# A change to a kernel

A Trainium2 kernel in raw Bass. Each change is traced through the code before it is run; then its result is given, and at the end why.

## The inputs

From the reference program:

~~~python
kernel_name = 'mk_gnn_resnorm_d1_gnn_r8_04a72b'
_drawn_inputs = setup_inputs
def setup_inputs(seed: int=0):
    np.random.seed(seed)
    _w = jnp.asarray
    def _rec_inputs():
        import jax
        import jax.numpy as jnp
        _gk = jax.random.key(seed)
        x = -0.0008691 + 1 * jax.random.normal(jax.random.fold_in(_gk, 1), (6250, 128), jnp.float32)
        _s = jax.random.randint(jax.random.fold_in(_gk, 2), (100000,), 0, 6250, jnp.int32)
        _d = jax.random.randint(jax.random.fold_in(_gk, 3), (100000,), 0, 6250, jnp.int32)
        _loop = jnp.arange(6250, dtype=jnp.int32)
        src = jnp.concatenate([_s, _d, _loop])
        dst = jnp.concatenate([_d, _s, _loop])
        _o = jnp.argsort(dst, stable=True)
        src = src[_o]
        dst = dst[_o]
        return (x, src, dst)
    x, src, dst = _rec_inputs()
    def _L0_gnn_setup():
        import jax, jax.numpy as jnp
        import numpy as np
        N_NODES = 1250
        N_EDGES = 80000
        IN_CH = 128
        OUT_CH = 128
        key = jax.random.key(seed)
        k1, k2, k3, k4 = jax.random.split(key, 4)
        x = jax.random.normal(k1, (N_NODES, IN_CH), dtype=jnp.float32)
        edge_index = jax.random.randint(k2, (2, N_EDGES), 0, N_NODES, dtype=jnp.int64)
        bound = 1.0 / np.sqrt(2 * IN_CH)
        W = jax.random.uniform(k3, (OUT_CH, 2 * IN_CH), dtype=jnp.float32, minval=-bound, maxval=bound)
        b = jax.random.uniform(k4, (OUT_CH,), dtype=jnp.float32, minval=-bound, maxval=bound)
        return {'x': x, 'W': W, 'b': b, 'edge_index': edge_index}
    _L0_gnn_all = _L0_gnn_setup()
    _L0_gnn_in = {k: v for k, v in _L0_gnn_all.items() if k in ('W', 'b')}
    del _L0_gnn_all
    return {'x': x, 'src': src, 'dst': dst, 'L0_gnn_W': _L0_gnn_in['W'], 'L0_gnn_b': _L0_gnn_in['b']}
def setup_inputs(seed=0):
    import zlib
    import numpy as np
    out = dict(_drawn_inputs(seed))
    spreads = {}
    factors = {}
    for name, (base, spread) in spreads.items():
        noise = np.random.default_rng([zlib.crc32(name.encode()), seed]).standard_normal(out[name].shape)
        drawn = base * np.exp(spread * noise) if base else spread * noise
        out[name] = jnp.asarray(drawn.astype(out[name].dtype))
    for name, factor in factors.items():
        out[name] = (out[name] * factor).astype(out[name].dtype)
    return out
~~~

## The kernel

This version passes the check below. Parts that the changes do not touch are left out, as marked.

~~~python
from contextlib import ExitStack
import concourse.bass as bass
from concourse import mybir
P = 128
F32 = mybir.dt.float32
BF16 = mybir.dt.bfloat16
I32 = mybir.dt.int32
I16 = mybir.dt.int16
ALU = mybir.AluOpType
ACT = mybir.ActivationFunctionType
AX_X = mybir.AxisListType.X
F32_MAX = 3.4028234663852886e38
ROUND = 12582912.0
FAR = float(1 << 20)
EPS = 1e-5
def largest_divisor(n, most):
    return max(d for d in range(1, most + 1) if n % d == 0)
def build(nc, x, src, dst, W, b, out):
    N, D = x.shape
    E, = src.shape
    HI = largest_divisor(N, P - 1)
    LO = N // HI
    EDGE_COLS = -(-E // P)
    LAST_COLS = E - (P - 1) * EDGE_COLS
    U = largest_divisor(EDGE_COLS // 2, 16)
    GU = U - 1
    BLOCKS = EDGE_COLS // U
    PAIRS = BLOCKS // 2
    PICKED = BLOCKS - 2
    assert PAIRS * 2 * U == EDGE_COLS and 0 < LAST_COLS <= EDGE_COLS and D == P
    HISTORY_ROWS = P * EDGE_COLS
    LOWEST_ROW = HISTORY_ROWS
    SPARE_ROW = HISTORY_ROWS + 1
    GROUP = 4
    GROUPS = -(-LO // GROUP)
    CHUNK_GROUPS = [0, 2, 5, 8, 11, GROUPS]
    CHUNKS = len(CHUNK_GROUPS) - 1
    CHUNK_LO = [min(g * GROUP, LO) for g in CHUNK_GROUPS]
    HOTS = 5
    HOT_LO = LO // HOTS
    HALF = P // 2
    WARM_UP = 24
    TAIL = 4
    HI_SPLIT = [(0, HI // 16 * 16), (HI // 16 * 16, HI)]
    EDGE_SPLIT = [(0, 112), (112, P - 1)]
    EDGE_LOADS = 2 * len(EDGE_SPLIT) + 5
    table = nc.dram_tensor("table", [N, D], F32, kind="Internal").ap()
    history = nc.dram_tensor("history", [SPARE_ROW + P, D], F32, kind="Internal").ap()
# ... lines 49 to 52 left out
    with ExitStack() as ctx:
        def sb(name, shape, dt=F32):
            return ctx.enter_context(nc.sbuf_tensor(name, shape, dt))
        def ps(name, shape):
            return ctx.enter_context(nc.psum_tensor(name, shape, F32))
        def sem(name):
            return ctx.enter_context(nc.semaphore(name))
# ... lines 60 to 65 left out
        M = sb("M", [P, LO, D])
# ... lines 67 to 74 left out
        before = sb("before", [P, P])
# ... lines 76 to 80 left out
        node = sb("node", [P, LO, HALF], I16)
        src_sb = sb("src_sb", [P, EDGE_COLS], I32)
        dst_f = sb("dst_f", [P, EDGE_COLS + 2])
        dst_i = dst_f[:, :].bitcast(I32)
        change = sb("change", [P, EDGE_COLS + 1])
        work = sb("work", [P, EDGE_COLS])
        col_i = work[:, :].bitcast(I32)
        hi_bf = sb("hi_bf", [P, EDGE_COLS], BF16)
        lo_bf = sb("lo_bf", [P, EDGE_COLS], BF16)
        stage = [sb(f"stage{i}", [P, U], I32) for i in range(2)]
# ... lines 91 to 96 left out
        hot_src = sb("hot_src", [P, 2, LO, P], BF16)
        slow_B = M[:, :, :].rearrange("p l d -> p (l d)")[:, 0:N]
        slow_max = hot_src[:, :, :, :].rearrange("p s l e -> p (s l e)").bitcast(F32)[:, 0:N]
        SLOW_HI = [(h, min(h + 512 // LO, HI)) for h in range(0, HI, 512 // LO)]
# ... lines 101 to 107 left out
        end_idx = sb("end_idx", [P, LO], I32)
        nonempty = sb("nonempty", [P, LO])
        ones_lo = sb("ones_lo", [P, LO])
        flags = sb("flags", [P, 2])
        caps = sb("caps", [P, 2])
        full_bc = sb("full_bc", [P, P])
        full_capT = sb("full_capT", [P, P])
        first_end = sb("first_end", [P, 1])
        has_end = sb("has_end", [P, 1])
        falls = sb("falls", [P, 1])
        ones_col = sb("ones_col", [P, 1])
        unsorted_i = sb("unsorted_i", [1, 1], I32)
        base_i = sb("base_i", [P, 2], I32)
        base_f = sb("base_f", [P, 2])
        fix_from = sb("fix_from", [P, 1])
# ... lines 123 to 143 left out
        s_const = sem("s_const")
# ... lines 145 to 148 left out
        s_edges = sem("s_edges")
        s_node_i = sem("s_node_i")
        s_node = sem("s_node")
        s_dst = sem("s_dst")
        s_change = sem("s_change")
        s_zeros = sem("s_zeros")
        s_wdiff = sem("s_wdiff")
        s_order = sem("s_order")
        s_porder = sem("s_porder")
        s_unsorted = sem("s_unsorted")
        s_slow_pB = sem("s_slow_pB")
# ... lines 160 to 175 left out
        s_dve = sem("s_dve")
        s_lowest = sem("s_lowest")
        s_lowest_out = sem("s_lowest_out")
        s_fullbc = sem("s_fullbc")
# ... lines 180 to 185 left out
        s_hot = sem("s_hot")
# ... lines 187 to 189 left out
        s_src_row = sem("s_src_row")
        s_hot_src = sem("s_hot_src")
        s_picked = sem("s_picked")
# ... lines 193 to 213 left out
        LAST = (BLOCKS - 1) % 2
        def group_lo(g):
            return g * GROUP, min((g + 1) * GROUP, LO)
        def chunk_of(g):
            return max(c for c in range(CHUNKS) if CHUNK_GROUPS[c] <= g)
        @block.sync
        def _(sp):
            sp.dma_start(w_sb[:, :], W).then_inc(s_w, 16)
            def load_x(c, done):
                for h0, h1 in HI_SPLIT:
                    sp.dma_start(x_sb[h0:h1, CHUNK_LO[c]:CHUNK_LO[c + 1], :],
                                 x_rows[h0:h1, CHUNK_LO[c] * D:CHUNK_LO[c + 1] * D]).then_inc(done, 16)
            for c in range(CHUNKS):
                load_x(c, s_x[c])
            sp.wait_ge(s_edges_clear, 3)
            dst_main = dst[0:(P - 1) * EDGE_COLS].rearrange("(p k) -> p k", k=EDGE_COLS)
            dst_next = dst[EDGE_COLS:EDGE_COLS * P - EDGE_COLS].rearrange("(p k) -> p k", k=EDGE_COLS)
            for p0, p1 in EDGE_SPLIT:
                sp.dma_start(dst_i[p0:p1, 1:EDGE_COLS + 1], dst_main[p0:p1, :]).then_inc(s_edges, 16)
            sp.dma_start(dst_i[P - 1:P, 1:LAST_COLS + 1],
                         dst[(P - 1) * EDGE_COLS:E].rearrange("(a k) -> a k", a=1)).then_inc(s_edges, 16)
            sp.dma_start(dst_i[1:P, 0:1], dst_main[0:P - 1, EDGE_COLS - 1:EDGE_COLS],
                         allow_slow_non_contiguous=True).then_inc(s_edges, 16)
            sp.dma_start(dst_i[0:P - 2, EDGE_COLS + 1:EDGE_COLS + 2], dst_next[:, 0:1],
                         allow_slow_non_contiguous=True).then_inc(s_edges, 16)
            sp.dma_start(dst_i[P - 2:P - 1, EDGE_COLS + 1:EDGE_COLS + 2],
                         dst[(P - 1) * EDGE_COLS:(P - 1) * EDGE_COLS + 1].rearrange("(a k) -> a k", a=1)
                         ).then_inc(s_edges, 16)
            src_main = src[0:(P - 1) * EDGE_COLS].rearrange("(p k) -> p k", k=EDGE_COLS)
            for p0, p1 in EDGE_SPLIT:
                sp.dma_start(src_sb[p0:p1, :], src_main[p0:p1, :]).then_inc(s_edges, 16)
            sp.dma_start(src_sb[P - 1:P, 0:LAST_COLS],
                         src[(P - 1) * EDGE_COLS:E].rearrange("(a k) -> a k", a=1)).then_inc(s_edges, 16)
            for c in range(CHUNKS):
                sp.wait_ge(s_B, CHUNK_GROUPS[c + 1])
                for h0, h1 in HI_SPLIT:
                    sp.dma_start(table_rows[h0:h1, CHUNK_LO[c] * D:CHUNK_LO[c + 1] * D],
                                 M[h0:h1, CHUNK_LO[c]:CHUNK_LO[c + 1], :]).then_inc(s_table[c], 16)
            for k in range(GROUP):
                sp.dma_start(b_row[0:1, k * D:(k + 1) * D], b.rearrange("(a d) -> a d", a=1)).then_inc(s_w, 16)
            sp.wait_ge(s_lowest, 1)
            sp.dma_start(history[LOWEST_ROW:LOWEST_ROW + 1, :], lowest[0:1, :]).then_inc(s_lowest_out, 16)
            def write_history(j, par, u0=0, u1=U):
                sp.wait_ge(s_steps, j * U + u1)
                sp.dma_start(history_cols[:, bass.ds(j * (U * D) + u0 * D, (u1 - u0) * D)],
                             running[par][:, u0:u1, :].rearrange("p u d -> p (u d)")
                             ).then_inc(s_history[par], 16)
            with sp.Fori(0, PAIRS - 1) as i:
                for par in range(2):
                    write_history(i * 2 + par, par)
            write_history(BLOCKS - 2, 0)
            write_history(BLOCKS - 1, 1, 0, 2 * TAIL)
            write_history(BLOCKS - 1, 1, 2 * TAIL, U)
            sp.wait_ge(s_picked, PICKED)
            sp.wait_ge(s_fix_read, 16)
            for c in range(CHUNKS):
                load_x(c, s_x_again[c])
            for g in range(GROUPS):
                l0, l1 = group_lo(g)
                sp.wait_ge(s_normed, l1)
                for h0, h1 in HI_SPLIT:
                    sp.dma_start(out_rows[h0:h1, l0 * D:l1 * D], M[h0:h1, l0:l1, :]).then_inc(s_out, 16)
            sp.wait_ge(s_out, 16 * len(HI_SPLIT) * GROUPS)
        @block.gpsimd
        def _(pool):
            pool.memset(ident[:, :], 0.0).then_inc(s_const, 1)
            pool.memset(before[:, :], 0.0).then_inc(s_const, 1)
            pool.memset(dst_i[:, LAST_COLS + 1:EDGE_COLS + 2], N).then_inc(s_edges_clear, 1)
            pool.memset(dst_i[:, 0:1], -1).then_inc(s_edges_clear, 1)
            pool.memset(src_sb[:, LAST_COLS:EDGE_COLS], 0).then_inc(s_edges_clear, 1)
            pool.wait_ge(s_const, 2)
            pool.affine_select(out=ident[:, :], in_=ident[:, :], compare_op=ALU.not_equal, fill=1.0,
                               base=0, pattern=[[-1, P]], channel_multiplier=1).then_inc(s_const, 1)
            pool.affine_select(out=before[:, :], in_=before[:, :], compare_op=ALU.is_ge, fill=1.0,
                               base=0, pattern=[[-1, P]], channel_multiplier=1).then_inc(s_const, 1)
            pool.iota(digit_i[:, :], pattern=[[1, P]], base=0, channel_multiplier=0).then_inc(s_const, 1)
            pool.iota(col_i, pattern=[[1, EDGE_COLS]], base=0, channel_multiplier=0).then_inc(s_const, 1)
            pool.iota(base_i[:, 0:1], pattern=[[0, 1]], base=0, channel_multiplier=EDGE_COLS).then_inc(s_const, 1)
            pool.iota(base_i[:, 1:2], pattern=[[0, 1]], base=SPARE_ROW, channel_multiplier=1
                      ).then_inc(s_const, 1)
            pool.iota(node_i[:, :], pattern=[[1, LO]], base=0, channel_multiplier=LO).then_inc(s_node_i, 1)
            pool.wait_ge(s_node_i, 1)
            pool.tensor_copy(node[:, :, :], node_i[:, :].unsqueeze(2).to_broadcast([P, LO, HALF])
                             ).then_inc(s_node, 1)
            pool.wait_ge(s_edges, 16 * EDGE_LOADS)
            pool.tensor_copy(dst_f[:, :], dst_i[:, :]).then_inc(s_dst, 1)
            for c in range(CHUNKS):
                pool.wait_ge(s_table[c], 16 * len(HI_SPLIT))
            def gather_row(par, u, landed):
                pool.indirect_dma_start(
                    out=rows[par][:, u, :], out_offset=None, in_=table[:, :],
                    in_offset=bass.IndirectOffsetOnAxis(ap=stage[par][:, u:u + 1], axis=0),
                ).then_inc(landed, 16)
            def clear_to_gather(j):
                pool.wait_ge(s_staged, j + 1)
                pool.wait_ge(s_steps, (j - 1) * U)
                pool.sem_inc(s_go, 1)
# ... lines 311 to 325 left out
            for par in range(2):
                pool.wait_ge(s_history[par], 16 * (PAIRS + par))
            pool.wait_ge(s_lowest_out, 16)
            pool.indirect_dma_start(
                out=fix_rows[:, :], out_offset=None, in_=history[0:HISTORY_ROWS, :],
                in_offset=bass.IndirectOffsetOnAxis(ap=fix_from_i[:, 0:1], axis=0)).then_inc(s_fix_read, 16)
            pool.wait_ge(s_fixed, 1)
            pool.indirect_dma_start(
                out=history[:, :], out_offset=bass.IndirectOffsetOnAxis(ap=fix_to_i[:, 0:1], axis=0),
                in_=fixed[:, :], in_offset=None).then_inc(s_fix_written, 16)
            pool.wait_ge(s_fix_written, 16)
            pool.wait_ge(s_ends, 1)
            pool.wait_ge(s_unsorted, 1)
            unsorted = pool.value_load(unsorted_i[0:1, 0:1], min_val=0, max_val=1)
            with pool.If(unsorted > 0):
                pool.wait_ge(s_slow_rows, GROUPS + 1)
                for h0, h1 in HI_SPLIT:
                    pool.dma_start(history[0:N, :].rearrange("(h l) d -> h (l d)", l=LO)[h0:h1, :],
# ... lines 344 to 352 left out
        @block.scalar
        def _(act):
            for g in range(GROUPS):
                l0, l1 = group_lo(g)
                act.wait_ge(s_pB, g + 1)
                act.copy(M[0:HI, l0:l1, :].rearrange("p l d -> p (l d)"),
                         p_B[g % 2][0:HI, 0:(l1 - l0) * D]).then_inc(s_B, 1)
            def stage_block(j, i, par, first):
                if not first:
                    act.wait_ge(s_rows[par], (i - 1) * (16 * GU) + 16 * U)
                act.copy(stage[par][:, :], src_sb[:, bass.ds(j * U, U)]).then_inc(s_staged, 1)
            def src_to_row(q, par):
                if isinstance(q, int) and q == 0:
                    pass
                else:
                    act.wait_ge(s_psrc, q)
                act.copy(src_wide[:, :], src_sb[:, bass.ds(q * U + (2 * U + GU), 1)].to_broadcast([P, P])
                         ).then_inc(s_wide, 1)
                act.wait_ge(s_psrc, q + 1)
                if not (isinstance(q, int) and q < 2):
                    act.wait_ge(s_hot_src, (q - 1) * HOTS)
                act.copy(src_row[par][:, :], p_src[:, 0:P]).then_inc(s_src_row, 1)
            act.wait_ge(s_edges, 16 * EDGE_LOADS)
            for par in range(2):
                stage_block(par, 0, par, True)
            act.wait_ge(s_pxT, GROUPS)
            act.wait_ge(s_B, GROUPS)
            for n in range(3):
                for c in range(CHUNKS):
                    l0, l1 = CHUNK_LO[c], CHUNK_LO[c + 1]
                    if n:
                        act.wait_ge(s_rest[n - 1], c + 1)
                    act.copy(parts[n][0:HI, l0:l1, :], M[0:HI, l0:l1, :]).then_inc(s_part[n], 1)
            for q in range(2):
                src_to_row(q, q)
            with act.Fori(1, PAIRS - 1) as i:
                for par in range(2):
                    stage_block(i * 2 + par, i, par, False)
                for par in range(2):
                    src_to_row(i * 2 + par, par)
            for par in range(2):
                stage_block(BLOCKS - 2 + par, PAIRS - 1, par, False)
            def scale_and_shift(g):
                l0, l1 = group_lo(g)
                act.wait_ge(s_shift, g + 1)
                for l in range(l0, l1):
                    act.activation(M[0:HI, l, :], x_sb[0:HI, l, :], ACT.Identity,
                                   scale=rstd[0:HI, l:l + 1], bias=shift[0:HI, l:l + 1]).then_inc(s_normed, 1)
            for g in range(GROUPS):
                l0, l1 = group_lo(g)
                w = (l1 - l0) * D
                act.wait_ge(s_sum, g + 1)
                if g >= 2:
                    act.wait_ge(s_finite, g - 1)
                act.activation(size[0:HI, g % 2, 0:w], M[0:HI, l0:l1, :].rearrange("p l d -> p (l d)"),
                               ACT.Abs).then_inc(s_size, 1)
                if g:
                    scale_and_shift(g - 1)
                act.wait_ge(s_var, g + 1)
                act.activation(std[0:HI, l0:l1], mean_var[0:HI, l0:l1, 1], ACT.Sqrt,
                               bias=eps[0:HI, 0:1]).then_inc(s_std, 1)
            scale_and_shift(GROUPS - 1)
        @block.tensor
        def _(pe):
            pe.wait_ge(s_zeros, 1)
            for _ in range(WARM_UP):
                pe.matmul(p_count[:, 0:P], zeros[:, :], zeros[:, :], start=True, stop=True)
            pe.wait_ge(s_const, 4)
            pe.wait_ge(s_wdiff, 1)
            pe.transpose(p_w[:, 0:D], w_sb[:, D:2 * D], ident[:, :]).then_inc(s_pw, 1)
            pe.transpose(p_w[:, D:2 * D], w_diff[:, :], ident[:, :]).then_inc(s_pw, 1)
            def transpose_x(g):
                l0, l1 = group_lo(g)
                pe.wait_ge(s_x[chunk_of(g)], 16 * len(HI_SPLIT))
                if g >= 2:
                    pe.wait_ge(s_xT, g - 1)
                for l in range(l0, l1):
                    mm = pe.transpose(p_xT[g % 2][:, (l - l0) * HI:(l - l0 + 1) * HI],
                                      x_sb[0:HI, l, :], ident[0:HI, 0:HI])
                mm.then_inc(s_pxT, 1)
            def project_B(g):
                l0, l1 = group_lo(g)
                pe.wait_ge(s_xT, g + 1)
                if g == 0:
                    pe.wait_ge(s_wT, 2)
                if g >= 2:
                    pe.wait_ge(s_B, g - 1)
                for l in range(l0, l1):
                    mm = pe.matmul(p_B[g % 2][0:HI, (l - l0) * D:(l - l0 + 1) * D], xT[:, l, :], w2T[:, :],
                                   start=True, stop=True)
                mm.then_inc(s_pB, 1)
            transpose_x(0)
            for g in range(GROUPS):
                if g + 1 < GROUPS:
                    transpose_x(g + 1)
                project_B(g)
            def turn_src(q):
                pe.wait_ge(s_wide, q + 1)
                if not (isinstance(q, int) and q == 0):
                    pe.wait_ge(s_src_row, q)
                pe.transpose(p_src[:, 0:P], src_wide[:, :], ident[:, :]).then_inc(s_psrc, 1)
            def pick_rows(q, par):
                if not (isinstance(q, int) and q < 2):
                    pe.wait_ge(s_steps, (q + 1) * U)
                for l in range(LO):
                    if l % HOT_LO == 0:
                        pe.wait_ge(s_hot_src, q * HOTS + (l // HOT_LO + 1))
                    for n in range(3):
                        mm = pe.matmul(p_picked[par][:, 0:D], hot_src[0:HI, par, l, :], parts[n][0:HI, l, :],
                                       start=(l == 0 and n == 0), stop=(l == LO - 1 and n == 2))
                mm.then_inc(s_picked, 1)
            def count_block(j, par):
                pe.wait_ge(s_hot, (j + 1) * 2)
                for u in range(U):
                    mm = pe.matmul(p_count[0:HI, 0:LO], hot_hi[par][:, u, :], hot_lo[par][:, u, :],
                                   start=False, stop=False, skip_group_check=True)
                mm.then_inc(s_counted, 1)
            pe.matmul(p_count[0:HI, 0:LO], zeros[:, 0:HI], zeros[:, 0:LO], start=True, stop=False,
                      skip_group_check=True)
            turn_src(0)
            turn_src(1)
            pe.wait_ge(s_part[2], CHUNKS)
            pick_rows(0, 0)
            turn_src(2)
            pick_rows(1, 1)
            for j in range(3):
                count_block(j, j % 2)
            def rows_and_counts(j, par):
                turn_src(j)
                count_block(j, par)
                pick_rows(j - 1, 1 - par)
            rows_and_counts(3, 1)
            with pe.Fori(2, PAIRS - 1) as i:
                for par in range(2):
                    rows_and_counts(i * 2 + par, par)
            pe.wait_ge(s_fullbc, 1)
            pe.transpose(p_small[:, 0:P], full_bc[:, :], ident[:, :]).then_inc(s_pfull, 1)
            count_block(BLOCKS - 2, 0)
            count_block(BLOCKS - 1, 1)
            pick_rows(PICKED - 1, 1)
            pe.wait_ge(s_order, 1)
            pe.matmul(p_order[0:1, 0:1], falls[:, 0:1], ones_col[:, 0:1],
                      start=True, stop=True).then_inc(s_porder, 1)
            pe.wait_ge(s_rowsum, 1)
            pe.matmul(p_small[0:HI, P:P + 1], before[0:HI, 0:HI], rowsum[0:HI, 0:1],
                      start=True, stop=True).then_inc(s_poffset, 1)
            pe.wait_ge(s_steps, EDGE_COLS)
            pe.transpose(p_carry[:, 0:P], running[LAST][:, U - 1, :], ident[:, :]).then_inc(s_pT, 1)
# ... lines 501 to 504 left out
            with pe.If(unsorted > 0):
                for c, (h0, h1) in enumerate(SLOW_HI):
                    if c >= 2:
                        pe.wait_ge(s_slow_B, c - 1)
                    pe.matmul(p_B[c % 2][:, 0:(h1 - h0) * LO], w2T[:, :],
                              xT[:, :, h0:h1].rearrange("c l h -> c h l"),
                              start=True, stop=True).then_inc(s_slow_pB, 1)
                pe.wait_ge(s_slow_edges, 1)
                for g in range(GROUPS):
# ... lines 514 to 520 left out
                    mm.then_inc(s_slow_turned, 1)
                pe.wait_ge(s_slow_rows, GROUPS)
            pe.wait_ge(s_w, 16 * (1 + GROUP))
            for g in range(GROUPS):
# ... lines 525 to 534 left out
        def _(dve):
            done = [0]
            def chain(ins):
                done[0] += 1
                ins.then_inc(s_dve, 1)
                dve.wait_ge(s_dve, done[0])
            dve.memset(zeros[:, :], 0.0).then_inc(s_zeros, 1)
            dve.memset(lowest[:, :], -F32_MAX).then_inc(s_lowest, 1)
# ... lines 543 to 549 left out
            dve.wait_ge(s_w, 16)
            dve.tensor_tensor(w_diff[:, :], w_sb[:, 0:D], w_sb[:, D:2 * D], ALU.subtract).then_inc(s_wdiff, 1)
            dve.wait_ge(s_pw, 2)
            dve.tensor_copy(w2T[:, :], p_w[:, 0:D]).then_inc(s_wT, 1)
            dve.tensor_copy(wdT[:, :], p_w[:, D:2 * D]).then_inc(s_wT, 1)
            for g in range(GROUPS):
                l0, l1 = group_lo(g)
                dve.wait_ge(s_pxT, g + 1)
                dve.tensor_copy(xT[:, l0:l1, :].rearrange("p l h -> p (l h)"),
                                p_xT[g % 2][:, 0:(l1 - l0) * HI]).then_inc(s_xT, 1)
            dve.wait_ge(s_dst, 1)
            dve.wait_ge(s_const, 8)
            chain(dve.tensor_tensor(change[:, :], dst_f[:, 1:EDGE_COLS + 2], dst_f[:, 0:EDGE_COLS + 1],
                                    ALU.not_equal))
            chain(dve.tensor_copy(work[:, :], col_i))
            dve.tensor_reduce(flags[:, 1:2], change[:, 0:EDGE_COLS], AX_X, ALU.max)
            chain(dve.scalar_tensor_tensor(out=work[:, :], in0=change[:, 1:EDGE_COLS + 1], scalar=-FAR,
                                           in1=work[:, :], op0=ALU.mult, op1=ALU.add))
            dve.tensor_reduce(first_end[:, :], work[:, :], AX_X, ALU.min)
            chain(dve.tensor_copy(flags[:, 0:1], change[:, 0:1]))
            chain(dve.memset(change[:, 0:1], 1.0))
            for t in (change, flags):
                o = caps if t is flags else change
                chain(dve.tensor_scalar(o[:, :], t[:, :], -2.0, 1.0, ALU.mult, ALU.add))
                chain(dve.tensor_scalar(o[:, :], o[:, :], F32_MAX, None, ALU.mult))
            dve.tensor_copy(full_bc[:, :], caps[:, 1:2].to_broadcast([P, P])).then_inc(s_fullbc, 1)
            def subtract_part(n):
                for c in range(CHUNKS):
                    l0, l1 = CHUNK_LO[c], CHUNK_LO[c + 1]
                    dve.wait_ge(s_part[n], c + 1)
                    if n == 0:
                        dve.wait_ge(s_table[c], 16 * len(HI_SPLIT))
                    dve.tensor_tensor(M[0:HI, l0:l1, :], M[0:HI, l0:l1, :], parts[n][0:HI, l0:l1, :],
                                      ALU.subtract).then_inc(s_rest[n], 1)
            def one_hot_src(q, par):
                dve.wait_ge(s_src_row, q + 1)
                if not (isinstance(q, int) and q < 2):
                    dve.wait_ge(s_picked, q - 1)
                row = src_row[par][:, :].rearrange("p (a e) -> p a e", e=HALF)
                for h in range(HOTS):
                    l0 = h * HOT_LO
                    dve.tensor_tensor(
                        hot_src[:, par, l0:l0 + HOT_LO, :].rearrange("p l (a e) -> p l a e", e=HALF),
                        row.unsqueeze(1).to_broadcast([P, HOT_LO, 2, HALF]),
                        node[:, l0:l0 + HOT_LO, :].unsqueeze(2).to_broadcast([P, HOT_LO, 2, HALF]),
                        ALU.is_equal).then_inc(s_hot_src, 1)
            def one_hots_dst(j, par):
                if not (isinstance(j, int) and j < 2):
                    dve.wait_ge(s_counted, j - 1)
                for hot, dig, width in ((hot_hi, hi_bf, HI), (hot_lo, lo_bf, LO)):
                    dve.tensor_tensor(hot[par][:, :, :],
                                      dig[:, bass.ds(j * U, U)].unsqueeze(2).to_broadcast([P, U, width]),
                                      digit[:, 0:width].unsqueeze(1).to_broadcast([P, U, width]),
                                      ALU.is_equal).then_inc(s_hot, 1)
            def fold(j, i, par, tail=False):
                first = isinstance(j, int) and j < 2
                if not tail:
                    dve.wait_ge(s_rows[par], i * (16 * GU) + 16 * U)
                if not first:
                    dve.wait_ge(s_history[par], i * 16)
                for u in range(U):
                    earlier = running[par][:, u - 1, :] if u else running[1 - par][:, U - 1, :]
                    row = rows[par][:, u, :]
                    if tail and u < GU and u % TAIL == 0:
                        dve.wait_ge(s_rows_tail[u // TAIL], 16 * (min(u + TAIL, GU) - u))
                    if u == GU and not first:
                        dve.wait_ge(s_picked, j - 1)
                        row = p_picked[par][:, 0:D]
                    if not (first and j == 0 and u == 0):
                        dve.wait_ge(s_steps, j * U + u)
                    dve.scalar_tensor_tensor(out=running[par][:, u, :], in0=earlier,
                                             scalar=change[:, bass.ds(j * U + u, 1)],
                                             in1=row, op0=ALU.min, op1=ALU.max).then_inc(s_steps, 1)
            subtract_part(0)
            dst_own = dst_f[:, 1:EDGE_COLS + 1]
            dve.tensor_copy(digit[:, :], digit_i[:, :])
            chain(dve.tensor_scalar(work[:, :], dst_own, (LO - 1) / 2.0, 1.0 / LO, ALU.subtract, ALU.mult))
            chain(dve.tensor_scalar(work[:, :], work[:, :], ROUND, None, ALU.add))
            chain(dve.tensor_scalar(work[:, :], work[:, :], ROUND, None, ALU.subtract))
            subtract_part(1)
            fold(0, 0, 0)
            dve.wait_ge(s_node, 1)
            one_hot_src(0, 0)
            dve.tensor_copy(hi_bf[:, :], work[:, :])
            chain(dve.scalar_tensor_tensor(out=lo_bf[:, :], in0=work[:, :], scalar=-float(LO), in1=dst_own,
                                           op0=ALU.mult, op1=ALU.add))
            one_hots_dst(0, 0)
            fold(1, 0, 1)
            one_hot_src(1, 1)
            one_hots_dst(1, 1)
            fold(2, 1, 0)
            for j in range(2, 5):
                one_hots_dst(j, j % 2)
            def block_work(j, i, par):
                one_hot_src(j - 1, 1 - par)
                fold(j, i, par)
                one_hots_dst(j + 2, par)
            block_work(3, 1, 1)
            with dve.Fori(2, PAIRS - 1) as i:
                for par in range(2):
                    block_work(i * 2 + par, i, par)
            one_hot_src(PICKED - 1, 1)
            fold(BLOCKS - 2, PAIRS - 1, 0)
            chain(dve.tensor_copy(base_f[:, :], base_i[:, :]))
            chain(dve.tensor_scalar(has_end[:, :], first_end[:, :], 0.0, None, ALU.is_lt))
            chain(dve.scalar_tensor_tensor(out=first_end[:, :], in0=has_end[:, :], scalar=FAR,
                                           in1=first_end[:, :], op0=ALU.mult, op1=ALU.add))
            chain(dve.tensor_tensor(fix_from[:, :], first_end[:, :], base_f[:, 0:1], ALU.add))
            chain(dve.tensor_tensor(fix_to[:, :], fix_from[:, :], base_f[:, 1:2], ALU.subtract))
            chain(dve.scalar_tensor_tensor(out=fix_to[:, :], in0=fix_to[:, :], scalar=has_end[:, 0:1],
                                           in1=base_f[:, 1:2], op0=ALU.mult, op1=ALU.add))
            dve.tensor_copy(fix_from_i[:, :], fix_from[:, :])
            chain(dve.tensor_copy(fix_to_i[:, :], fix_to[:, :]))
            chain(dve.tensor_tensor(work[:, :], dst_f[:, 1:EDGE_COLS + 1], dst_f[:, 0:EDGE_COLS], ALU.is_lt))
            dve.tensor_reduce(falls[:, :], work[:, :], AX_X, ALU.max).then_inc(s_order, 1)
            dve.wait_ge(s_pfull, 1)
            chain(dve.tensor_copy(full_capT[:, :], p_small[:, 0:P]))
            dve.wait_ge(s_counted, BLOCKS)
            chain(dve.tensor_copy(count[0:HI, :], p_count[0:HI, 0:LO]))
            chain(dve.tensor_tensor_scan(upto[0:HI, :], ones_lo[0:HI, :], count[0:HI, :], 0.0,
                                         ALU.mult, ALU.add))
            dve.tensor_copy(rowsum[0:HI, :], upto[0:HI, LO - 1:LO]).then_inc(s_rowsum, 1)
            chain(dve.tensor_scalar(nonempty[0:HI, :], count[0:HI, :], 0.0, None, ALU.is_gt))
            chain(dve.tensor_scalar(upto[0:HI, :], upto[0:HI, :], -1.0 - LOWEST_ROW, None, ALU.add))
            fold(BLOCKS - 1, PAIRS - 1, 1, tail=True)
            dve.wait_ge(s_poffset, 1)
            chain(dve.tensor_copy(offset[0:HI, :], p_small[0:HI, P:P + 1]))
            chain(dve.scalar_tensor_tensor(out=upto[0:HI, :], in0=upto[0:HI, :], scalar=offset[0:HI, 0:1],
# ... lines 678 to 684 left out
            dve.tensor_tensor_scan(carryT[:, 1:P + 1], full_capT[:, :], p_carry[:, 0:P], 0.0,
                                   ALU.min, ALU.max).then_inc(s_carryT, 1)
            dve.wait_ge(s_pcarry, 1)
            dve.wait_ge(s_fix_read, 16)
            dve.scalar_tensor_tensor(out=fixed[:, :], in0=p_carry[:, P:2 * P], scalar=caps[:, 0:1],
                                     in1=fix_rows[:, :], op0=ALU.min, op1=ALU.max).then_inc(s_fixed, 1)
            dve.wait_ge(s_unsorted, 1)
            unsorted = dve.value_load(unsorted_i[0:1, 0:1], min_val=0, max_val=1)
            with dve.If(unsorted > 0):
# ... lines 694 to 699 left out
                with dve.Fori(0, E) as e:
# ... lines 701 to 704 left out
                    dve.drain()
                dve.memset(falls[:, :], 0.0).then_inc(s_slow_edges, 1)
                for g in range(GROUPS):
                    l0, l1 = group_lo(g)
# ... lines 709 to 713 left out
            def norm_factors(g):
                l0, l1 = group_lo(g)
                dve.wait_ge(s_std, g + 1)
                chain(dve.reciprocal(rstd[0:HI, l0:l1], std[0:HI, l0:l1]))
                dve.scalar_tensor_tensor(out=shift[0:HI, l0:l1], in0=mean_var[0:HI, l0:l1, 0], scalar=-1.0,
                                         in1=rstd[0:HI, l0:l1], op0=ALU.mult, op1=ALU.mult).then_inc(s_shift, 1)
            for g in range(GROUPS):
                l0, l1 = group_lo(g)
# ... lines 722 to 745 left out
_INS = ['x', 'src', 'dst', 'L0_gnn_W', 'L0_gnn_b']
_OUTS = [((6250, 128), 'float32')]
def kernel(**inputs):
# ... lines 749 to 753 left out
    for name in _INS:
        a = np.ascontiguousarray(inputs[name])
        arrays[f"in_{name}_dram"] = a
        args.append(nc.dram_tensor(f"in_{name}_dram", a.shape, mybir.dt.from_np(a.dtype), kind="ExternalInput").ap())
    for i, (shape, dtype) in enumerate(_OUTS):
        args.append(nc.dram_tensor(f"out_{i}_dram", shape, mybir.dt.from_np(np.dtype(dtype)), kind="ExternalOutput").ap())
# ... lines 760 to 763 left out
~~~

## The check

Each version is built for the chip and then run in the instruction-level simulator with its race detector on. The run must end, and the outputs must be finite and agree with the reference within bounds. A version can fail by a data race, a semaphore race, a deadlock, NaN or inf, wrong values, a read of memory that it has not written, or a refusal by the build. The simulator fills memory that was never written with NaN and refuses most reads of bytes that still belong to an earlier tile. The race detector takes semaphore waits and drains, with what follows from them, as order. Queue order serves between TensorE's matmuls and transposes, except in the row-tile case below; on another engine it does not order a compute instruction's write after an earlier compute instruction's read, whatever the distance. It also counts as data races, when nothing orders them, two engines on one PSUM bank and 32-partition quadrant, reads included; two matmuls from different row tiles of one tiling mode into one bank and quadrant; and two Pool instructions in which different Q7 cores both read or both write the same 16 partitions, the cores being counted from each operand's start partition. A wait on an engine's compute instruction covers its earlier compute instructions. Most reads of SBUF or PSUM bytes last written under another tensor's name are refused, padding included.

## Change 1, to the kernel above

~~~diff
--- before.py
+++ after.py
@@ -11,7 +11,6 @@
 AX_X = mybir.AxisListType.X
 F32_MAX = 3.4028234663852886e38
 ROUND = 12582912.0
-FAR = float(1 << 20)
 EPS = 1e-5
 def largest_divisor(n, most):
     return max(d for d in range(1, most + 1) if n % d == 0)
@@ -20,14 +19,14 @@
     E, = src.shape
     HI = largest_divisor(N, P - 1)
     LO = N // HI
-    EDGE_COLS = -(-E // P)
+    U = 10
+    PAIRS = -(-E // (P * 2 * U))
+    BLOCKS = 2 * PAIRS
+    EDGE_COLS = BLOCKS * U
     LAST_COLS = E - (P - 1) * EDGE_COLS
-    U = largest_divisor(EDGE_COLS // 2, 16)
     GU = U - 1
-    BLOCKS = EDGE_COLS // U
-    PAIRS = BLOCKS // 2
     PICKED = BLOCKS - 2
-    assert PAIRS * 2 * U == EDGE_COLS and 0 < LAST_COLS <= EDGE_COLS and D == P
+    assert 0 < LAST_COLS <= EDGE_COLS and D == P
     HISTORY_ROWS = P * EDGE_COLS
     LOWEST_ROW = HISTORY_ROWS
     SPARE_ROW = HISTORY_ROWS + 1
@@ -36,7 +35,7 @@
     CHUNK_GROUPS = [0, 2, 5, 8, 11, GROUPS]
     CHUNKS = len(CHUNK_GROUPS) - 1
     CHUNK_LO = [min(g * GROUP, LO) for g in CHUNK_GROUPS]
-    HOTS = 5
+    HOTS = largest_divisor(LO, U)
     HOT_LO = LO // HOTS
     HALF = P // 2
     WARM_UP = 24
@@ -82,9 +81,9 @@
         src_sb = sb("src_sb", [P, EDGE_COLS], I32)
         dst_f = sb("dst_f", [P, EDGE_COLS + 2])
         dst_i = dst_f[:, :].bitcast(I32)
-        change = sb("change", [P, EDGE_COLS + 1])
+        rise = sb("rise", [P, EDGE_COLS + 1])
+        cap = sb("cap", [P, EDGE_COLS])
         work = sb("work", [P, EDGE_COLS])
-        col_i = work[:, :].bitcast(I32)
         hi_bf = sb("hi_bf", [P, EDGE_COLS], BF16)
         lo_bf = sb("lo_bf", [P, EDGE_COLS], BF16)
         stage = [sb(f"stage{i}", [P, U], I32) for i in range(2)]
@@ -108,11 +107,11 @@
         end_idx = sb("end_idx", [P, LO], I32)
         nonempty = sb("nonempty", [P, LO])
         ones_lo = sb("ones_lo", [P, LO])
-        flags = sb("flags", [P, 2])
         caps = sb("caps", [P, 2])
         full_bc = sb("full_bc", [P, P])
         full_capT = sb("full_capT", [P, P])
-        first_end = sb("first_end", [P, 1])
+        past_first = sb("past_first", [P, 1])
+        first_run = sb("first_run", [P, 1])
         has_end = sb("has_end", [P, 1])
         falls = sb("falls", [P, 1])
         ones_col = sb("ones_col", [P, 1])
@@ -150,10 +149,12 @@
         s_node_i = sem("s_node_i")
         s_node = sem("s_node")
         s_dst = sem("s_dst")
-        s_change = sem("s_change")
+        s_rise = sem("s_rise")
+        s_past_first = sem("s_past_first")
+        s_cap = sem("s_cap")
+        s_runs = sem("s_runs")
         s_zeros = sem("s_zeros")
         s_wdiff = sem("s_wdiff")
-        s_order = sem("s_order")
         s_porder = sem("s_porder")
         s_unsorted = sem("s_unsorted")
         s_slow_pB = sem("s_slow_pB")
@@ -287,7 +288,6 @@
             pool.affine_select(out=before[:, :], in_=before[:, :], compare_op=ALU.is_ge, fill=1.0,
                                base=0, pattern=[[-1, P]], channel_multiplier=1).then_inc(s_const, 1)
             pool.iota(digit_i[:, :], pattern=[[1, P]], base=0, channel_multiplier=0).then_inc(s_const, 1)
-            pool.iota(col_i, pattern=[[1, EDGE_COLS]], base=0, channel_multiplier=0).then_inc(s_const, 1)
             pool.iota(base_i[:, 0:1], pattern=[[0, 1]], base=0, channel_multiplier=EDGE_COLS).then_inc(s_const, 1)
             pool.iota(base_i[:, 1:2], pattern=[[0, 1]], base=SPARE_ROW, channel_multiplier=1
                       ).then_inc(s_const, 1)
@@ -295,8 +295,9 @@
             pool.wait_ge(s_node_i, 1)
             pool.tensor_copy(node[:, :, :], node_i[:, :].unsqueeze(2).to_broadcast([P, LO, HALF])
                              ).then_inc(s_node, 1)
-            pool.wait_ge(s_edges, 16 * EDGE_LOADS)
-            pool.tensor_copy(dst_f[:, :], dst_i[:, :]).then_inc(s_dst, 1)
+            pool.wait_ge(s_dst, 1)
+            pool.tensor_tensor(rise[:, :], dst_f[:, 1:EDGE_COLS + 2], dst_f[:, 0:EDGE_COLS + 1],
+                               ALU.subtract).then_inc(s_rise, 1)
             for c in range(CHUNKS):
                 pool.wait_ge(s_table[c], 16 * len(HI_SPLIT))
             def gather_row(par, u, landed):
@@ -353,6 +354,9 @@
         @block.scalar
         def _(act):
             for g in range(GROUPS):
+                if g == GROUPS // 2:
+                    act.wait_ge(s_edges, 16 * EDGE_LOADS)
+                    act.copy(dst_f[:, :], dst_i[:, :]).then_inc(s_dst, 1)
                 l0, l1 = group_lo(g)
                 act.wait_ge(s_pB, g + 1)
                 act.copy(M[0:HI, l0:l1, :].rearrange("p l d -> p (l d)"),
@@ -372,23 +376,32 @@
                 if not (isinstance(q, int) and q < 2):
                     act.wait_ge(s_hot_src, (q - 1) * HOTS)
                 act.copy(src_row[par][:, :], p_src[:, 0:P]).then_inc(s_src_row, 1)
-            act.wait_ge(s_edges, 16 * EDGE_LOADS)
             for par in range(2):
                 stage_block(par, 0, par, True)
             act.wait_ge(s_pxT, GROUPS)
             act.wait_ge(s_B, GROUPS)
             for n in range(3):
+                if n:
+                    src_to_row(n - 1, n - 1)
                 for c in range(CHUNKS):
                     l0, l1 = CHUNK_LO[c], CHUNK_LO[c + 1]
                     if n:
                         act.wait_ge(s_rest[n - 1], c + 1)
                     act.copy(parts[n][0:HI, l0:l1, :], M[0:HI, l0:l1, :]).then_inc(s_part[n], 1)
-            for q in range(2):
-                src_to_row(q, q)
-            with act.Fori(1, PAIRS - 1) as i:
+            act.wait_ge(s_cap, 1)
+            act.activation(rise[:, :], rise[:, :], ACT.Relu, scale=-1.0, accum_out=falls[:, 0:1]
+                           ).then_inc(s_runs, 1)
+            act.wait_ge(s_past_first, 1)
+            act.wait_ge(s_runs, 1)
+            act.activation(rise[:, 0:EDGE_COLS], dst_f[:, 1:EDGE_COLS + 1], ACT.Relu, scale=-1.0,
+                           bias=past_first[:, 0:1], accum_out=first_run[:, 0:1]).then_inc(s_runs, 1)
+            for q in range(2, 4):
+                stage_block(q, 1, q % 2, False)
+            for q in range(2, 4):
+                src_to_row(q, q % 2)
+            with act.Fori(2, PAIRS - 1) as i:
                 for par in range(2):
                     stage_block(i * 2 + par, i, par, False)
-                for par in range(2):
                     src_to_row(i * 2 + par, par)
             for par in range(2):
                 stage_block(BLOCKS - 2 + par, PAIRS - 1, par, False)
@@ -462,7 +475,7 @@
                                        start=(l == 0 and n == 0), stop=(l == LO - 1 and n == 2))
                 mm.then_inc(s_picked, 1)
             def count_block(j, par):
-                pe.wait_ge(s_hot, (j + 1) * 2)
+                pe.wait_ge(s_hot, j * 2 + 2)
                 for u in range(U):
                     mm = pe.matmul(p_count[0:HI, 0:LO], hot_hi[par][:, u, :], hot_lo[par][:, u, :],
                                    start=False, stop=False, skip_group_check=True)
@@ -472,25 +485,23 @@
             turn_src(0)
             turn_src(1)
             pe.wait_ge(s_part[2], CHUNKS)
-            pick_rows(0, 0)
-            turn_src(2)
-            pick_rows(1, 1)
-            for j in range(3):
-                count_block(j, j % 2)
-            def rows_and_counts(j, par):
-                turn_src(j)
+            def picks_and_counts(j, par, turn=True):
+                if turn:
+                    turn_src(j + 2)
+                pick_rows(j, par)
                 count_block(j, par)
-                pick_rows(j - 1, 1 - par)
-            rows_and_counts(3, 1)
-            with pe.Fori(2, PAIRS - 1) as i:
+            for j in range(2):
+                picks_and_counts(j, j)
+            with pe.Fori(1, PAIRS - 2) as i:
                 for par in range(2):
-                    rows_and_counts(i * 2 + par, par)
+                    picks_and_counts(i * 2 + par, par)
+            for j in range(BLOCKS - 4, BLOCKS - 2):
+                picks_and_counts(j, j % 2, turn=False)
             pe.wait_ge(s_fullbc, 1)
             pe.transpose(p_small[:, 0:P], full_bc[:, :], ident[:, :]).then_inc(s_pfull, 1)
             count_block(BLOCKS - 2, 0)
             count_block(BLOCKS - 1, 1)
-            pick_rows(PICKED - 1, 1)
-            pe.wait_ge(s_order, 1)
+            pe.wait_ge(s_runs, 1)
             pe.matmul(p_order[0:1, 0:1], falls[:, 0:1], ones_col[:, 0:1],
                       start=True, stop=True).then_inc(s_porder, 1)
             pe.wait_ge(s_rowsum, 1)
@@ -558,21 +569,14 @@
                 dve.tensor_copy(xT[:, l0:l1, :].rearrange("p l h -> p (l h)"),
                                 p_xT[g % 2][:, 0:(l1 - l0) * HI]).then_inc(s_xT, 1)
             dve.wait_ge(s_dst, 1)
-            dve.wait_ge(s_const, 8)
-            chain(dve.tensor_tensor(change[:, :], dst_f[:, 1:EDGE_COLS + 2], dst_f[:, 0:EDGE_COLS + 1],
-                                    ALU.not_equal))
-            chain(dve.tensor_copy(work[:, :], col_i))
-            dve.tensor_reduce(flags[:, 1:2], change[:, 0:EDGE_COLS], AX_X, ALU.max)
-            chain(dve.scalar_tensor_tensor(out=work[:, :], in0=change[:, 1:EDGE_COLS + 1], scalar=-FAR,
-                                           in1=work[:, :], op0=ALU.mult, op1=ALU.add))
-            dve.tensor_reduce(first_end[:, :], work[:, :], AX_X, ALU.min)
-            chain(dve.tensor_copy(flags[:, 0:1], change[:, 0:1]))
-            chain(dve.memset(change[:, 0:1], 1.0))
-            for t in (change, flags):
-                o = caps if t is flags else change
-                chain(dve.tensor_scalar(o[:, :], t[:, :], -2.0, 1.0, ALU.mult, ALU.add))
-                chain(dve.tensor_scalar(o[:, :], o[:, :], F32_MAX, None, ALU.mult))
-            dve.tensor_copy(full_bc[:, :], caps[:, 1:2].to_broadcast([P, P])).then_inc(s_fullbc, 1)
+            dve.wait_ge(s_const, 7)
+            dve.tensor_scalar(past_first[:, :], dst_f[:, 1:2], 1.0, None, ALU.add).then_inc(s_past_first, 1)
+            dve.wait_ge(s_rise, 1)
+            dve.tensor_scalar(cap[:, :], rise[:, 0:EDGE_COLS], 0.0, 0.5, ALU.is_equal, ALU.subtract
+                              ).then_inc(s_cap, 1)
+            dve.wait_ge(s_cap, 1)
+            chain(dve.tensor_scalar(cap[:, :], cap[:, :], F32_MAX, 2.0, ALU.mult, ALU.mult))
+            chain(dve.memset(cap[:, 0:1], -F32_MAX))
             def subtract_part(n):
                 for c in range(CHUNKS):
                     l0, l1 = CHUNK_LO[c], CHUNK_LO[c + 1]
@@ -581,18 +585,18 @@
                         dve.wait_ge(s_table[c], 16 * len(HI_SPLIT))
                     dve.tensor_tensor(M[0:HI, l0:l1, :], M[0:HI, l0:l1, :], parts[n][0:HI, l0:l1, :],
                                       ALU.subtract).then_inc(s_rest[n], 1)
-            def one_hot_src(q, par):
-                dve.wait_ge(s_src_row, q + 1)
-                if not (isinstance(q, int) and q < 2):
-                    dve.wait_ge(s_picked, q - 1)
+            def one_hot_src(q, par, h):
+                if h == 0:
+                    dve.wait_ge(s_src_row, q + 1)
+                    if not (isinstance(q, int) and q < 2):
+                        dve.wait_ge(s_picked, q - 1)
                 row = src_row[par][:, :].rearrange("p (a e) -> p a e", e=HALF)
-                for h in range(HOTS):
-                    l0 = h * HOT_LO
-                    dve.tensor_tensor(
-                        hot_src[:, par, l0:l0 + HOT_LO, :].rearrange("p l (a e) -> p l a e", e=HALF),
-                        row.unsqueeze(1).to_broadcast([P, HOT_LO, 2, HALF]),
-                        node[:, l0:l0 + HOT_LO, :].unsqueeze(2).to_broadcast([P, HOT_LO, 2, HALF]),
-                        ALU.is_equal).then_inc(s_hot_src, 1)
+                l0 = h * HOT_LO
+                dve.tensor_tensor(
+                    hot_src[:, par, l0:l0 + HOT_LO, :].rearrange("p l (a e) -> p l a e", e=HALF),
+                    row.unsqueeze(1).to_broadcast([P, HOT_LO, 2, HALF]),
+                    node[:, l0:l0 + HOT_LO, :].unsqueeze(2).to_broadcast([P, HOT_LO, 2, HALF]),
+                    ALU.is_equal).then_inc(s_hot_src, 1)
             def one_hots_dst(j, par):
                 if not (isinstance(j, int) and j < 2):
                     dve.wait_ge(s_counted, j - 1)
@@ -601,7 +605,7 @@
                                       dig[:, bass.ds(j * U, U)].unsqueeze(2).to_broadcast([P, U, width]),
                                       digit[:, 0:width].unsqueeze(1).to_broadcast([P, U, width]),
                                       ALU.is_equal).then_inc(s_hot, 1)
-            def fold(j, i, par, tail=False):
+            def fold(j, i, par, hot=True, tail=False):
                 first = isinstance(j, int) and j < 2
                 if not tail:
                     dve.wait_ge(s_rows[par], i * (16 * GU) + 16 * U)
@@ -618,8 +622,10 @@
                     if not (first and j == 0 and u == 0):
                         dve.wait_ge(s_steps, j * U + u)
                     dve.scalar_tensor_tensor(out=running[par][:, u, :], in0=earlier,
-                                             scalar=change[:, bass.ds(j * U + u, 1)],
+                                             scalar=cap[:, bass.ds(j * U + u, 1)],
                                              in1=row, op0=ALU.min, op1=ALU.max).then_inc(s_steps, 1)
+                    if hot and u < HOTS:
+                        one_hot_src(j, par, u)
             subtract_part(0)
             dst_own = dst_f[:, 1:EDGE_COLS + 1]
             dve.tensor_copy(digit[:, :], digit_i[:, :])
@@ -627,41 +633,40 @@
             chain(dve.tensor_scalar(work[:, :], work[:, :], ROUND, None, ALU.add))
             chain(dve.tensor_scalar(work[:, :], work[:, :], ROUND, None, ALU.subtract))
             subtract_part(1)
+            dve.wait_ge(s_node, 1)
             fold(0, 0, 0)
-            dve.wait_ge(s_node, 1)
-            one_hot_src(0, 0)
             dve.tensor_copy(hi_bf[:, :], work[:, :])
             chain(dve.scalar_tensor_tensor(out=lo_bf[:, :], in0=work[:, :], scalar=-float(LO), in1=dst_own,
                                            op0=ALU.mult, op1=ALU.add))
-            one_hots_dst(0, 0)
             fold(1, 0, 1)
-            one_hot_src(1, 1)
-            one_hots_dst(1, 1)
-            fold(2, 1, 0)
-            for j in range(2, 5):
+            for j in range(2):
+                one_hots_dst(j, j)
+            with dve.Fori(1, PAIRS - 1) as i:
+                for par in range(2):
+                    fold(i * 2 + par, i, par)
+                    one_hots_dst(i * 2 + par, par)
+            for k, (first, last) in enumerate(((0, 1), (0, EDGE_COLS))):
+                dve.tensor_tensor(caps[:, k:k + 1], dst_f[:, first:first + 1], dst_f[:, last:last + 1],
+                                  ALU.is_equal).then_inc(s_dve, 1)
+            done[0] += 2
+            dve.wait_ge(s_dve, done[0])
+            chain(dve.tensor_scalar(caps[:, :], caps[:, :], 0.5, F32_MAX, ALU.subtract, ALU.mult))
+            chain(dve.tensor_scalar(caps[:, :], caps[:, :], 2.0, None, ALU.mult))
+            dve.tensor_copy(full_bc[:, :], caps[:, 1:2].to_broadcast([P, P])).then_inc(s_fullbc, 1)
+            fold(BLOCKS - 2, PAIRS - 1, 0, hot=False)
+            for j in range(BLOCKS - 2, BLOCKS):
                 one_hots_dst(j, j % 2)
-            def block_work(j, i, par):
-                one_hot_src(j - 1, 1 - par)
-                fold(j, i, par)
-                one_hots_dst(j + 2, par)
-            block_work(3, 1, 1)
-            with dve.Fori(2, PAIRS - 1) as i:
-                for par in range(2):
-                    block_work(i * 2 + par, i, par)
-            one_hot_src(PICKED - 1, 1)
-            fold(BLOCKS - 2, PAIRS - 1, 0)
             chain(dve.tensor_copy(base_f[:, :], base_i[:, :]))
-            chain(dve.tensor_scalar(has_end[:, :], first_end[:, :], 0.0, None, ALU.is_lt))
-            chain(dve.scalar_tensor_tensor(out=first_end[:, :], in0=has_end[:, :], scalar=FAR,
-                                           in1=first_end[:, :], op0=ALU.mult, op1=ALU.add))
-            chain(dve.tensor_tensor(fix_from[:, :], first_end[:, :], base_f[:, 0:1], ALU.add))
+            chain(dve.tensor_tensor(has_end[:, :], dst_f[:, 1:2], dst_f[:, EDGE_COLS + 1:EDGE_COLS + 2],
+                                    ALU.not_equal))
+            dve.wait_ge(s_runs, 2)
+            chain(dve.tensor_scalar(fix_from[:, :], first_run[:, :], float(EDGE_COLS), -1.0, ALU.min, ALU.add))
+            chain(dve.tensor_tensor(fix_from[:, :], fix_from[:, :], base_f[:, 0:1], ALU.add))
             chain(dve.tensor_tensor(fix_to[:, :], fix_from[:, :], base_f[:, 1:2], ALU.subtract))
             chain(dve.scalar_tensor_tensor(out=fix_to[:, :], in0=fix_to[:, :], scalar=has_end[:, 0:1],
                                            in1=base_f[:, 1:2], op0=ALU.mult, op1=ALU.add))
             dve.tensor_copy(fix_from_i[:, :], fix_from[:, :])
             chain(dve.tensor_copy(fix_to_i[:, :], fix_to[:, :]))
-            chain(dve.tensor_tensor(work[:, :], dst_f[:, 1:EDGE_COLS + 1], dst_f[:, 0:EDGE_COLS], ALU.is_lt))
-            dve.tensor_reduce(falls[:, :], work[:, :], AX_X, ALU.max).then_inc(s_order, 1)
             dve.wait_ge(s_pfull, 1)
             chain(dve.tensor_copy(full_capT[:, :], p_small[:, 0:P]))
             dve.wait_ge(s_counted, BLOCKS)
~~~

### Trace

1. Hunks in order.
 - Constants: `FAR` goes; U = 10, PAIRS, BLOCKS, EDGE_COLS and `HOTS = largest_divisor(LO, U)` are new.
 - SBUF: `change`, `col_i`, `flags`, `first_end` go; `rise`, `cap`, `past_first`, `first_run` come.
 - Semaphores: `s_change`, `s_order` go; `s_rise`, `s_past_first`, `s_cap`, `s_runs` come.
 - Pool: the column iota goes, the dst cast goes, a subtract into `rise` comes.
 - ACT: takes the dst cast at g = 6, two Relu sums, and a new order of `stage_block` and `src_to_row`.
 - PE: `picks_and_counts` replaces `rows_and_counts`; `p_order` waits on `s_runs`.
 - DVE: `cap`, later `caps`/`full_bc`, one `one_hot_src` piece per fold step, new end-of-run arithmetic.

2. Numbers. N = 6250, E = 206250, HI = 125, LO = 50. PAIRS = ceil(206250/2560) = 81, BLOCKS = 162, EDGE_COLS = 1620, LAST_COLS = 206250 − 127·1620 = 510, GU = 9, PICKED = 160, HOTS = 10, HOT_LO = 5, GROUPS = 13. `dst_next` spans 1620 to 205740, which is 126 rows of 1620, as its P − 2 destination partitions need. The memset from column 511 and the 510-column load of partition 127 tile that row. The geometry agrees.

3. Space. `rise` and `cap` add about 6.5 KB per partition over `change`. U falling from 13 to 10 cuts `running` and `rows` by 3072 bytes each if shaped by U, and the dst one-hots by about 2 KB. Growth is not positive on what is printed; the allocations themselves are partly left out: kernel.

4. Is `dst_f` safe now that ACT casts it? `act.wait_ge(s_edges, 16 * EDGE_LOADS)` precedes the copy, and SP issued those loads after `s_edges_clear` 3. They sit ahead of SP's `s_B` waits, so ACT pausing at g = 6 cannot block them. Pool and DVE both wait on `s_dst`. The cast closes there.

5. Who touches `rise`? Pool writes it and increments `s_rise`; DVE reads it for `cap` and increments `s_cap`; ACT waits `s_cap` before overwriting in place. The second activation waits `s_runs` 1 before writing `rise` again, and `s_past_first` before its bias read. The Trainium skill's ScalarE page gives ACTIVATE a per-partition bias and an accumulator output, so the form exists. No pair is left unordered.

6. Are the values the same? `cap` becomes ±0.5, then 0.5·F32_MAX·2 = F32_MAX, always finite, negative where dst changes; column 0 is −F32_MAX as before. `caps` compares `dst_f` column 0 with 1 and with 1620, which for sorted dst equals the old flags. Relu(first + 1 − dst) is 1 on the first run and 0 after it, so `first_run − 1` is the old first end. `has_end` compares column 1 with 1621. For sorted input these agree. `falls` is 0; the conversion of `p_order` to `unsorted_i` is left out: kernel.

7. Does dropping the iota upset `s_const`? Increments are two memsets, two selects, `digit_i` and two `base_i` iotas: 7, matching `dve.wait_ge(s_const, 7)`. PE's wait for 4 still follows both selects.

8. Start-up order. ACT runs `src_to_row(0)` before n = 1; PE's `turn_src(0)` needs only `s_wide` 1 and follows the projections. `turn_src(1)` needs `s_src_row` 1. Then PE waits `s_part[2]`, whose last increments need DVE's `subtract_part(1)`, which comes before any fold. DVE's fold(0) waits `s_src_row` 1, fold(1) waits 2. `src_to_row(2)` needs `s_psrc` 3 from `turn_src(2)` and `s_hot_src` 10 from fold(0). Every wait has an earlier source.

9. A middle trip, j = 100. fold(100) at u = 0 waits `s_src_row` 101 and `s_picked` 99; PE's pick 98 comes after `turn_src(100)`, and needs `s_steps` 990 and `s_hot_src` up to 990, all from fold 98. `src_to_row(100)` needs `s_hot_src` 990, also fold 98. `one_hots_dst(100)` waits `s_counted` 99, that is count 98. No cycle is formed. `hot_src[par]` is rewritten only after pick 98 by the `s_picked` wait, and `src_row[par]` only after block 98's one-hots.

10. Could `p_order`, now gated by an early `s_runs`, meet a PSUM reader? On PE it follows `count_block(160)`, which waits `s_hot` 322, issued by DVE after fold(160); ACT's last `p_src` read precedes pick 159 through `s_src_row` and `s_hot_src`. The old readers it was ordered behind are still covered.

11. The ends. ACT's calls of `src_to_row` are q = 0, 1, then 2, 3, then `act.Fori(2, PAIRS - 1)`, i = 2..79, giving q = 4..159: 160 increments of `s_src_row` in all. PE turns 0..159: 0, 1, then j + 2 for j = 0..157; the last two picks have `turn=False`. The DVE loop folds 2..159, with its last `s_src_row` wait at 160. These match.

12. The last two folds. `fold(BLOCKS - 2, PAIRS - 1, 0, hot=False)` skips the one-hots. What of block 161? The line `fold(BLOCKS - 1, PAIRS - 1, 1, tail=True)` lies beyond the last hunk and is unchanged. The new signature is `def fold(j, i, par, hot=True, tail=False)`, so hot is True here, and `if hot and u < HOTS:` does not look at `tail`. After step u = 0, `one_hot_src(161, 1, 0)` runs with h = 0 and issues `dve.wait_ge(s_src_row, q + 1)`, a wait for 162.

13. Can anything raise `s_src_row` to 162? Its increment is in `src_to_row`, on ACT, whose block is printed whole; it stops at 160. After that ACT goes to `stage_block(160)`, `stage_block(161)`, then the normalisation, waiting on `s_sum`. DVE stays at the wait with `s_steps` = 1611, so SP's final history writes, waiting for 1618 and 1620, never start, and PE stops at `pe.wait_ge(s_steps, EDGE_COLS)`. Everything downstream waits on DVE.

14. Weighing. No race, bad value or illegal operand was found in the printed lines ahead of this point. The unanswered `s_src_row` wait occurs on every schedule, independently of the data, in the last block. The forecast is a hang: DVE waits for 162 in block 161's fold while ACT has supplied only 160.

Verdict before the run: it deadlocks (chance of passing: 3 in 100).

### Result

The version deadlocked.

~~~text
DeadlockException: Deadlock detected!
simulate(): machine quiescent with 18 timeline(s) still parked — deadlock:
  core 0 I-128: parked on SemWait { wait: SyncWait { sync_type: semaphore, id: 161, ant_name: Some("s_steps"), wait_mode: sem_ge_imm, wait_value: Some(1618), wait_reg: None }, receive_overhead_ns: 0 }
  core 0 I-2196: parked on SemWait { wait: SyncWait { sync_type: semaphore, id: 161, ant_name: Some("s_steps"), wait_mode: sem_ge_imm, wait_value: Some(1620), wait_reg: None }, receive_overhead_ns: 29 }
  core 0 I-2831: parked on SemWait { wait: SyncWait { sync_type: semaphore, id: 166, ant_name: Some("s_src_row"), wait_mode: sem_ge_imm, wait_value: Some(162), wait_reg: None }, receive_overhead_ns: 11 }
  core 0 I-413: parked on SemWait { wait: SyncWait { sync_type: semaphore, id: 170, ant_name: Some("s_history1"), wait_mode: sem_ge_imm, wait_value: Some(1312), wait_reg: None }, receive_overhead_ns: 8 }
  core 0 I-742: parked on SemWait { wait: SyncWait { sync_type: semaphore, id: 193, ant_name: Some("s_sum"), wait_mode: sem_ge_imm, wait_value: Some(1), wait_reg: None }, receive_overhead_ns: 8 }
[cut]
~~~

## Trying a fix

Steps 12 and 13 found it: I-2831's `s_src_row` wait for 162 is block 161's; the `s_steps` waits for 1618 and 1620 follow from it. The message is cut. The tail call must pass `hot=False`, as block 160's does, because only `PICKED` = 160 rows are turned.

~~~diff
--- before.py
+++ after.py
@@ -677,5 +677,5 @@
             chain(dve.tensor_scalar(nonempty[0:HI, :], count[0:HI, :], 0.0, None, ALU.is_gt))
             chain(dve.tensor_scalar(upto[0:HI, :], upto[0:HI, :], -1.0 - LOWEST_ROW, None, ALU.add))
-            fold(BLOCKS - 1, PAIRS - 1, 1, tail=True)
+            fold(BLOCKS - 1, PAIRS - 1, 1, hot=False, tail=True)
             dve.wait_ge(s_poffset, 1)
             chain(dve.tensor_copy(offset[0:HI, :], p_small[0:HI, P:P + 1]))
~~~

Block 161's fold now issues no one-hot, so its remaining waits are for gathered rows, history, earlier steps and `s_picked` 160, which picks 0 to 159 supply. `s_steps` then reaches 1620 and releases SP and PE. The patch adds no count and no space. The risk is a second fault in the carry, the end-of-run fix or the normalisation, none of which has completed yet; the printed arithmetic agrees for sorted edges, so a pass is likely. Chance of passing: 87 in 100.

The patched version passed the check.

The run confirms that `hot=False` on the last call cures the fault under the check (the patched version was not run on a chip). It adds no order and gives up no part of the change, since no pick consumes one-hots for q = 161. The other call past the picks, for block 160, already has the flag. The check used its own drawn, sorted edges, so the branch under `unsorted > 0` stays unproven. The Pool gathers behind block 161's `s_rows_tail` waits are in lines left out, so that these waits end rests on the run.

## Why change 1 failed

The rule is that a wait for at least a count can end only if the program's increments can raise the semaphore to that count; here the code fixes both sides. Before the change, `fold` issued no one-hots: `one_hot_src` was called apart from it and ended with `one_hot_src(PICKED - 1, 1)`, so the tail call needed no flag. The Trainium skill's page on debugging hangs lists unsatisfiable semaphore waits as a cause, so a chip would hang too (not run).

The trace in hindsight. The forecast was right, by the true cause. Steps 12 and 13 decided it and hold, with step 11's count of the turned rows behind them.

Step 3 rested on allocations left out ("if shaped by U"), and step 6 left `unsorted_i` to unseen lines. Step 10's claim about `p_order` also lacks its printed allocation. The patched version differs by one argument, so under the check these doubts are settled for its inputs: space, races and values all held.

To carry over. When a helper gains semaphore waits, under a flag that defaults to on or without one, list every call, unchanged ones outside the hunks included, and compare the highest count waited for with the sum of the producer's increments.
